# A change to a kernel

A Trainium2 kernel in Tile for eight cores. Each change is traced through the code before it is run; then its result is given, and at the end why.

## The inputs

From the reference program:

~~~python
kernel_name = 'mk_hybrid_d1_jaxref_r4_7b71c8'
~~~

The reference program's inputs, by name, type and shape, before any split over the cores:

~~~text
L0_attn_a_x: bfloat16 [8, 512, 256]
L0_attn_a_qkv_w: bfloat16 [768, 256]
L0_attn_a_qkv_b: bfloat16 [768]
L0_attn_a_out_w: bfloat16 [256, 256]
L0_attn_a_out_b: bfloat16 [256]
L0_attn_b_Wq: bfloat16 [256, 256]
L0_attn_b_Wk: bfloat16 [256, 256]
L0_attn_b_Wv: bfloat16 [256, 256]
L0_attn_b_Wo: bfloat16 [256, 256]
L0_ffn_Wq: bfloat16 [256, 256]
L0_ffn_routers: bfloat16 [255, 256]
L0_ffn_leaf_keys: bfloat16 [256, 256]
L0_ffn_leaf_values: bfloat16 [256, 256]
L0_ffn_Wout_w: bfloat16 [256, 256]
L0_ffn_Wout_b: bfloat16 [256]
~~~

## The kernel

This version passes the check below.

~~~python
import contextlib
import numpy as np
from concourse import mybir
F32 = mybir.dt.float32
BF = mybir.dt.bfloat16
ALU = mybir.AluOpType
ACT = mybir.ActivationFunctionType
ENG = mybir.EngineType
EPS = 1e-5
GROUP = [list(range(8))]
def input_shard_spec():
    return {"L0_attn_a_x": (("core_a", "core_b", "hbm"), None, None)}
def _consts():
    fold = np.zeros((128, 128), np.float32)
    for p in range(128):
        for m in range(128):
            if p // 32 == m // 32 and p % 16 == m % 16:
                fold[p, m] = 1.0
    pos = np.arange(512, dtype=np.float32)
    rates = (10000.0 ** (-(2.0 * np.arange(8, dtype=np.float32)) / 16)).astype(np.float32)
    ang = pos[None, :] * rates[:, None]
    cs = np.zeros((128, 512), np.float32)
    for p in range(128):
        j = p % 32
        cs[p] = np.cos(ang[(j % 16) // 2]) if j < 16 else np.sin(ang[(j % 16) // 2])
    return fold, cs
class K:
    def __init__(self, tc, ins, outs):
        self.tc, self.nc, self.ins, self.outs = tc, tc.nc, ins, outs
    def tp(self, dst, src):
        self.nc.tensor.transpose(dst, src, self.ident[:])
    def pm(self, shape, dtype=F32):
        return self.psM.tile(shape, dtype, name="pm", tag="pm")
    def nat(self, key, rows, eng, name):
        n = (rows + 127) // 128
        t = self.const.tile([128, n, 256], BF, name=name)
        src = self.ins[key]
        if rows % 128 == 0:
            eng.dma_start(out=t[:], in_=src[:, :].rearrange("(n p) d -> p n d", p=128))
        else:
            full = rows // 128
            self.nc.gpsimd.memset(t[:, full, :], 0.0)
            if full:
                eng.dma_start(out=t[:, 0:full, :], in_=src[0:full * 128, :].rearrange("(n p) d -> p n d", p=128))
            eng.dma_start(out=t[0:rows - full * 128, full, :], in_=src[full * 128:rows, :])
        return t
    def g_wT(self, natt, name, b0=0):
        nc = self.nc
        ps = self.pm([128, 2, 2, 128], BF)
        for c in range(2):
            for b in range(2):
                self.tp(ps[:, c, b, :], natt[:, b0 + b, c * 128:(c + 1) * 128])
        t = self.const.tile([128, 2, 256], BF, name=name)
        nc.vector.tensor_copy(t[:], ps[:].rearrange("p c b o -> p c (b o)"))
        self.W[name] = t
        yield
    def g_wslots(self, natt, b0, name, rope):
        nc = self.nc
        t = self.const.tile([128, 2, 16, 32], BF, name=name)
        self.W[name] = t
        if not rope:
            nc.gpsimd.memset(t[:, :, :, 16:32], 0.0)
        ps = self.pm([128, 2, 2, 128], BF)
        for c in range(2):
            for b in range(2):
                self.tp(ps[:, c, b, :], natt[:, b0 + b, c * 128:(c + 1) * 128])
        src = ps[:].rearrange("p c b (h j) -> p c (b h) j", j=16)
        nc.vector.tensor_copy(t[:, :, :, 0:16], src)
        if rope:
            yield
            for c in range(2):
                s2 = t[:, c, :, 0:16].rearrange("p h (i two) -> p h i two", two=2)
                d2 = t[:, c, :, 16:32].rearrange("p h (i two) -> p h i two", two=2)
                nc.vector.tensor_scalar(d2[:, :, :, 0], s2[:, :, :, 1], -1.0, None, ALU.mult)
                nc.vector.tensor_copy(d2[:, :, :, 1], s2[:, :, :, 0])
        yield
    def rstd(self, mv, n, scale):
        nc = self.nc
        v = self.small.tile([128, n], F32, name="rs_v")
        nc.gpsimd.tensor_scalar(v[:], mv[:, :, 1], EPS, float(scale), ALU.add, ALU.mult)
        r = self.small.tile([128, n], F32, name="rs_r")
        nc.gpsimd.tensor_tensor(r[:], v[:], self.neghalf[:, 0:n], ALU.pow)
        return r
    def stats(self, x, n):
        nc = self.nc
        st = self.small.tile([128, n, 6], F32, name="bn_st")
        mv = self.small.tile([128, n, 2], F32, name="bn_mv")
        for i in range(n):
            nc.vector.bn_stats(st[:, i, :], x[:, i, :])
        for i in range(n):
            nc.vector.bn_aggr(mv[:, i, :], st[:, i, :])
        return mv
    def transpose_x(self, src, name):
        ps = self.pm([128, 2, 128], BF)
        for c in range(2):
            self.tp(ps[:, c, :], src[:, c * 128:(c + 1) * 128])
        t = self.work.tile([128, 2, 128], BF, name=name)
        self.nc.vector.tensor_copy(t[:], ps[:])
        return t
    def units(self, qt, nk, qT, kT, vx, causal):
        hpb = 4 // nk if nk in (1, 2, 4) else 1
        us = [dict(qt=qt, nk=nk, qT=qT, kT=kT, vx=vx, causal=causal, hpb=hpb, sp=sp, g0=g0)
              for g0 in range(0, 4, hpb) for sp in (0, 2)]
        acc = {}
        for i, u in enumerate(us):
            u["acc"] = acc
            u["last"] = i == len(us) - 1
            u["first"] = i == 0
        return us
    def emit_s(self, u):
        nc = self.nc
        nk, hpb, qt = u["nk"], u["hpb"], u["qt"]
        s = self.psS.tile([128, 2, 512], F32, name="s", tag="s")
        u["s"] = s
        for i in range(hpb):
            for kt in range(nk):
                for b in range(2):
                    g, sl = u["g0"] + i, 32 * (u["sp"] + b)
                    c0 = (i * nk + kt) * 128
                    nc.tensor.matmul(
                        s[:, b, c0:c0 + 128],
                        lhsT=u["kT"][sl:sl + 32, g, kt * 128:(kt + 1) * 128],
                        rhs=u["qT"][sl:sl + 32, g, qt * 128:(qt + 1) * 128],
                        start=True, stop=True)
    def emit_exp(self, u):
        nc = self.nc
        nk, hpb, s = u["nk"], u["hpb"], u["s"]
        w = hpb * nk * 128
        p = self.pp.tile([128, 2, 512], BF, name="p", tag="p")
        u["p"] = p
        nc.scalar.activation(p[:, :, 0:w], s[:, :, 0:w], ACT.Exp, scale=0.25)
        if u["causal"]:
            d = p[:, :, 0:w].rearrange("p b (i k q) -> p b i k q", i=hpb, k=nk)[:, :, :, nk - 1, :]
            nc.gpsimd.affine_select(
                out=d, in_=d, pattern=[[0, 2], [0, hpb], [1, 128]], compare_op=ALU.is_ge,
                fill=0.0, base=0, channel_multiplier=-1)
    def emit_av(self, u):
        nc = self.nc
        nk, hpb, p = u["nk"], u["hpb"], u["p"]
        if "t" not in u["acc"]:
            u["acc"]["t"] = self.psA.tile([128, 16, 17], F32, name="acc", tag="acc")
        acc = u["acc"]["t"]
        for b in range(2):
            for i in range(hpb):
                h = 4 * (u["g0"] + i) + u["sp"] + b
                for kt in range(nk):
                    c0 = (i * nk + kt) * 128
                    nc.tensor.matmul(acc[:, h, :], lhsT=p[:, b, c0:c0 + 128], rhs=u["vx"][:, kt, h, :],
                                     start=(kt == 0), stop=(kt == nk - 1))
    def g_attn_out(self, acc, woT, xres, res):
        nc = self.nc
        rec = self.small.tile([128, 16, 1], F32, name="rec")
        nc.vector.reciprocal(rec[:], acc[:, :, 16:17])
        at = self.work.tile([128, 256], BF, name="at")
        nc.vector.tensor_tensor(at[:].rearrange("p (h d) -> p h d", d=16), acc[:, :, 0:16],
                                rec[:].to_broadcast([128, 16, 16]), ALU.mult)
        yield
        atT = self.transpose_x(at[:], "atT")
        yield
        po = self.pm([128, 256])
        for c in range(2):
            nc.tensor.matmul(po[:], lhsT=atT[:, c, :], rhs=self.W[woT][:, c, :], start=(c == 0), stop=(c == 1))
        x1 = self.work.tile([128, 256], BF, name="x1")
        nc.vector.tensor_tensor(x1[:], po[:], xres, ALU.add)
        res.append(x1)
        yield
    def g_ffn(self, x1, out):
        nc = self.nc
        mv = self.stats(x1[:].unsqueeze(1), 1)
        r = self.rstd(mv, 1, 4.0)
        xT = self.transpose_x(x1[:], "xT")
        x1b = self.work.tile([128, 256], BF, name="x1b")
        nc.gpsimd.tensor_tensor(x1b[:], x1[:], self.wob[:], ALU.add)
        yield
        pl = self.pm([128, 256])
        for c in range(2):
            nc.tensor.matmul(pl[:], lhsT=xT[:, c, :], rhs=self.W["wgT"][:, c, :], start=(c == 0), stop=(c == 1))
        yield
        yield
        t = self.work.tile([128, 256], F32, name="tg")
        nc.scalar.activation(t[:, 0:255], pl[:, 0:255], ACT.Tanh, scale=r[:])
        lp = self.work.tile([128, 2], F32, name="lp0")
        nc.vector.tensor_scalar(lp[:, 0:1], t[:, 0:1], -1.0, 1.0, ALU.mult, ALU.add)
        nc.vector.tensor_scalar(lp[:, 1:2], t[:, 0:1], 1.0, None, ALU.add)
        for lv in range(1, 8):
            n = 1 << lv
            last = lv == 7
            nx = self.work.tile([128, n, 2], BF if last else F32, name=f"lp{lv}")
            g = t[:, n - 1:2 * n - 1]
            nc.vector.scalar_tensor_tensor(nx[:, :, 0], g, 1.0, lp[:], ALU.subtract, ALU.mult, reverse0=True)
            nc.vector.scalar_tensor_tensor(nx[:, :, 1], g, 1.0, lp[:], ALU.add, ALU.mult)
            lp = nx[:].rearrange("p n c -> p (n c)")
            if lv in (4, 6, 7):
                yield
        lpT = self.transpose_x(lp, "lpT")
        yield
        po = self.pm([128, 256])
        for c in range(2):
            nc.tensor.matmul(po[:], lhsT=lpT[:, c, :], rhs=self.W["vv"][:, c, :], start=(c == 0), stop=(c == 1))
        nc.vector.tensor_tensor(out, po[:], x1b[:], ALU.add)
        yield
    def proj(self, w, xT):
        nc = self.nc
        ps = self.pm([128, 4, 128])
        for g in range(4):
            for c in range(2):
                nc.tensor.matmul(ps[:, g, :], lhsT=w[:, c, 4 * g:4 * g + 4, :].rearrange("p h j -> p (h j)"),
                                 rhs=xT[:, c, :], start=(c == 0), stop=(c == 1))
        return ps
    def g_qkv_b(self, qt, x2):
        nc = self.nc
        mv = self.stats(x2.unsqueeze(1), 1)
        r = self.rstd(mv, 1, 1.0)
        yield
        yield
        xn = self.work.tile([128, 256], BF, name="xnb")
        nc.vector.tensor_scalar(xn[:], x2, mv[:, 0, 0:1], r[:], ALU.subtract, ALU.mult)
        yield
        xT = self.transpose_x(xn[:], "xnTb")
        yield
        csb = self.cs[:, qt * 128:(qt + 1) * 128].unsqueeze(1).to_broadcast([128, 4, 128])
        sl = slice(qt * 128, (qt + 1) * 128)
        pk = self.proj(self.W["wk_b"], xT)
        tk = self.work.tile([128, 4, 128], BF, name="tk")
        nc.vector.tensor_tensor(tk[:], pk[:], csb, ALU.mult)
        yield
        pq = self.proj(self.W["wq_b"], xT)
        nc.vector.tensor_tensor(self.qTb[:, :, sl], pq[:], csb, ALU.mult)
        yield
        pf = self.pm([128, 4, 128])
        nc.tensor.matmul(pf[:], lhsT=self.fold, rhs=tk[:], start=True, stop=True)
        nc.vector.tensor_copy(self.kTb[:, :, sl], pf[:])
        yield
        pv = self.pm([128, 256])
        for c in range(2):
            nc.tensor.matmul(pv[:], lhsT=xT[:, c, :], rhs=self.W["wv_b"][:, c, :], start=(c == 0), stop=(c == 1))
        nc.vector.tensor_copy(self.vxb[:, qt, :, 0:16], pv[:].rearrange("p (h d) -> p h d", d=16))
        yield
    def g_prep(self):
        nc, C = self.nc, self.const
        for qt in range(1, 4):
            yield from self.g_q(qt)
        yield from self.g_wT(self.wo_a, "woa")
        pvb = self.pm([128, 2])
        for c in range(2):
            nc.tensor.matmul(pvb[:, c:c + 1], lhsT=self.brow[:, 512 + c * 128:512 + (c + 1) * 128],
                             rhs=self.ones[:, 0:1], start=True, stop=True)
        vbb = C.tile([128, 2, 128], BF, name="vbb")
        nc.vector.tensor_copy(vbb[:], pvb[:].unsqueeze(2).to_broadcast([128, 2, 128]))
        yield
        pob = self.pm([128, 256])
        for c in range(2):
            nc.tensor.matmul(pob[:], lhsT=vbb[:, c, :], rhs=self.W["woa"][:, c, :], start=(c == 0), stop=(c == 1))
        oba = C.tile([128, 256], F32, name="oba")
        nc.vector.tensor_tensor(oba[:], pob[:], self.ob[:], ALU.add)
        for t in range(4):
            nc.gpsimd.tensor_tensor(self.xb[:, t, :], self.x[:, t, :], oba[:], ALU.add)
        yield
        wsum = C.tile([128, 2], F32, name="wsum")
        nc.vector.tensor_reduce(wsum[:], self.n_wq[:], mybir.AxisListType.X, ALU.add)
        wmean = C.tile([128, 2], F32, name="wmean")
        nc.vector.tensor_scalar(wmean[:], wsum[:], 1.0 / 256, None, ALU.mult)
        wqc = C.tile([128, 2, 256], BF, name="wqc")
        for b in range(2):
            nc.vector.tensor_scalar(wqc[:, b, :], self.n_wq[:, b, :], wmean[:, b:b + 1], None, ALU.subtract)
        yield from self.g_wT(self.n_rt, "rtT")
        wgT = C.tile([128, 2, 256], BF, name="wgT")
        pg = self.pm([128, 2, 256])
        for d in range(2):
            for e in range(2):
                nc.tensor.matmul(pg[:, d, :], lhsT=wqc[:, e, d * 128:(d + 1) * 128], rhs=self.W["rtT"][:, e, :],
                                 start=(e == 0), stop=(e == 1))
        nc.vector.tensor_copy(wgT[:], pg[:])
        self.W["wgT"] = wgT
        yield
        yield from self.g_wT(self.n_lv, "lvT")
        yield from self.g_wT(self.n_wo, "woT")
        vv = C.tile([128, 2, 256], BF, name="vv")
        pg = self.pm([128, 2, 256])
        for lf in range(2):
            for d in range(2):
                nc.tensor.matmul(pg[:, lf, :], lhsT=self.W["lvT"][:, d, lf * 128:(lf + 1) * 128], rhs=self.W["woT"][:, d, :],
                                 start=(d == 0), stop=(d == 1))
        nc.vector.tensor_scalar(vv[:], pg[:], 1.0 / 256, None, ALU.mult)
        self.W["vv"] = vv
        yield
        yield from self.g_wslots(self.n_bk, 0, "wk_b", True)
        yield from self.g_wslots(self.n_bq, 0, "wq_b", True)
        yield from self.g_wT(self.n_bv, "wv_b")
        yield from self.g_wT(self.n_bo, "wo_b")
    def g_q(self, qt):
        nc = self.nc
        ps = self.proj(self.W["wq_a"], self.xnT[:, :, qt * 128:(qt + 1) * 128])
        nc.vector.tensor_tensor(self.qTa[:, :, qt * 128:(qt + 1) * 128], ps[:],
                                self.bcol[:, 0:4].unsqueeze(2).to_broadcast([128, 4, 128]), ALU.add)
        yield
    def run(self):
        tc = self.tc
        with contextlib.ExitStack() as es:
            self.const = es.enter_context(tc.tile_pool(name="const", bufs=1))
            self.work = es.enter_context(tc.tile_pool(name="work", bufs=2))
            self.small = es.enter_context(tc.tile_pool(name="small", bufs=3))
            self.pp = es.enter_context(tc.tile_pool(name="pp", bufs=5))
            self.psS = es.enter_context(tc.psum_pool(name="psS", bufs=2))
            self.psA = es.enter_context(tc.psum_pool(name="psA", bufs=2))
            self.psM = es.enter_context(tc.psum_pool(name="psM", bufs=2))
            self.W = {}
            self.head()
            self.main()
    def head(self):
        tc, nc, ins, C = self.tc, self.nc, self.ins, self.const
        self.x = x = C.tile([128, 4, 256], BF, name="x")
        xin = ins["L0_attn_a_x"][0].rearrange("(t p) d -> p t d", p=128)
        nc.sync.dma_start(out=x[:, 0:2, :], in_=xin[:, 0:2, :])
        nc.scalar.dma_start(out=x[:, 2:4, :], in_=xin[:, 2:4, :])
        self.wqkv = wqkv = self.nat("L0_attn_a_qkv_w", 768, nc.sync, "wqkv")
        idt = C.tile([128, 128], BF, name="idt")
        nc.vector.memset(idt[:], 1.0)
        nc.gpsimd.affine_select(out=idt[:], in_=idt[:], pattern=[[-1, 128]], compare_op=ALU.is_equal,
                                fill=0.0, base=0, channel_multiplier=1)
        self.ident = idt[:]
        self.brow = brow = C.tile([1, 768], BF, name="brow")
        nc.scalar.dma_start(out=brow[:], in_=ins["L0_attn_a_qkv_b"][:].unsqueeze(0))
        self.neghalf = C.tile([128, 4], F32, name="neghalf")
        nc.vector.memset(self.neghalf[:], -0.5)
        epsc = C.tile([128, 1], F32, name="epsc")
        nc.vector.memset(epsc[:], EPS)
        bslot = C.tile([1, 2, 16, 32], BF, name="bslot")
        nc.vector.memset(bslot[:], 0.0)
        self.ones = C.tile([1, 128], BF, name="ones")
        nc.vector.memset(self.ones[:], 1.0)
        self.wo_a = self.nat("L0_attn_a_out_w", 256, nc.sync, "wo_a")
        self.ob = C.tile([128, 256], BF, name="ob")
        nc.sync.dma_start(out=self.ob[:], in_=ins["L0_attn_a_out_b"][:].partition_broadcast(128))
        self.n_wq = self.nat("L0_ffn_Wq", 256, nc.sync, "n_wq")
        self.n_rt = self.nat("L0_ffn_routers", 255, nc.sync, "n_rt")
        self.n_lv = self.nat("L0_ffn_leaf_values", 256, nc.sync, "n_lv")
        self.n_wo = self.nat("L0_ffn_Wout_w", 256, nc.sync, "n_wo")
        self.wob = C.tile([128, 256], BF, name="wob")
        nc.sync.dma_start(out=self.wob[:], in_=ins["L0_ffn_Wout_b"][:].partition_broadcast(128))
        self.n_bk = self.nat("L0_attn_b_Wk", 256, nc.sync, "n_bk")
        self.n_bq = self.nat("L0_attn_b_Wq", 256, nc.sync, "n_bq")
        self.n_bv = self.nat("L0_attn_b_Wv", 256, nc.sync, "n_bv")
        self.n_bo = self.nat("L0_attn_b_Wo", 256, nc.sync, "n_bo")
        fold, cs = _consts()
        self.cs = C.tile([128, 512], F32, name="cs")
        nc.sync.dma_start(out=self.cs[:], in_=nc.inline_tensor(cs, name="c_cs")[:, :])
        foldt = C.tile([128, 128], BF, name="foldt")
        nc.gpsimd.dma_start(out=foldt[:], in_=nc.inline_tensor(fold, name="c_fold")[:, :])
        self.fold = foldt[:]
        self.vxa = C.tile([128, 4, 16, 17], BF, name="vxa")
        self.vxb = C.tile([128, 4, 16, 17], BF, name="vxb")
        for g in (self.g_wslots(wqkv, 2, "wk_a", False), self.g_wslots(wqkv, 0, "wq_a", False)):
            for _ in g:
                pass
        nc.gpsimd.memset(self.vxa[:, :, :, 16:17], 1.0)
        nc.gpsimd.memset(self.vxb[:, :, :, 16:17], 1.0)
        mv = self.stats(x, 4)
        sd = self.small.tile([128, 4], F32, name="sd")
        nc.scalar.activation(sd[:], mv[:, :, 1], ACT.Sqrt, bias=epsc[:])
        r = self.small.tile([128, 4], F32, name="r0")
        nc.vector.reciprocal(r[:], sd[:])
        xn = C.tile([128, 4, 256], BF, name="xn")
        for t in range(4):
            eng = nc.gpsimd if t == 2 else nc.vector
            eng.tensor_scalar(xn[:, t, :], x[:, t, :], mv[:, t, 0:1], r[:, t:t + 1], ALU.subtract, ALU.mult)
        nc.vector.tensor_copy(bslot[:, :, :, 0:16], brow[:, 0:512].rearrange("p (t h j) -> p t h j", t=2, j=16))
        pb = self.pm([128, 8])
        bsl = bslot[:].rearrange("p t h j -> p (t h j)")
        for i in range(8):
            nc.tensor.matmul(pb[:, i:i + 1], lhsT=bsl[:, i * 128:(i + 1) * 128], rhs=self.ones[:, 0:1], start=True, stop=True)
        self.bcol = C.tile([128, 8], F32, name="bcol")
        nc.vector.tensor_copy(self.bcol[:], pb[:])
        self.xnT = xnT = C.tile([128, 2, 512], BF, name="xnT")
        for c in range(2):
            ps = self.pm([128, 4, 128], BF)
            for t in (0, 1, 3, 2):
                self.tp(ps[:, t, :], xn[:, t, c * 128:(c + 1) * 128])
            if c == 0:
                nc.vector.tensor_copy(xnT[:, c, :], ps[:].rearrange("p t q -> p (t q)"))
            else:
                nc.scalar.copy(xnT[:, c, :], ps[:].rearrange("p t q -> p (t q)"))
        self.qTa = C.tile([128, 4, 512], BF, name="qTa")
        self.kTa = C.tile([128, 4, 512], BF, name="kTa")
        self.qTb = C.tile([128, 4, 512], BF, name="qTb")
        self.kTb = C.tile([128, 4, 512], BF, name="kTb")
        self.xb = C.tile([128, 4, 256], F32, name="xb")
        def kproj(g, eng):
            ps = self.pm([128, 512])
            for c in range(2):
                nc.tensor.matmul(ps[:], lhsT=self.W["wk_a"][:, c, 4 * g:4 * g + 4, :].rearrange("p h j -> p (h j)"),
                                 rhs=xnT[:, c, :], start=(c == 0), stop=(c == 1))
            bc = self.bcol[:, 4 + g:5 + g]
            if eng is nc.scalar:
                nc.scalar.activation(self.kTa[:, g, :], ps[:], ACT.Identity, bias=bc)
            else:
                nc.vector.tensor_scalar(self.kTa[:, g, :], ps[:], bc, None, ALU.add)
        kproj(0, nc.scalar)
        for _ in self.g_q(0):
            pass
        kproj(1, nc.scalar)
        self.kproj = kproj
    def g_head2(self):
        nc = self.nc
        self.kproj(2, nc.vector)
        yield
        self.kproj(3, nc.vector)
        yield
        yield from self.g_wT(self.wqkv, "wv_a", 4)
        for t in range(4):
            pv = self.pm([128, 256])
            for c in range(2):
                nc.tensor.matmul(pv[:], lhsT=self.xnT[:, c, t * 128:(t + 1) * 128], rhs=self.W["wv_a"][:, c, :],
                                 start=(c == 0), stop=(c == 1))
            nc.vector.tensor_copy(self.vxa[:, t, :, 0:16], pv[:].rearrange("p (h d) -> p h d", d=16))
            yield
    def main(self):
        tc, nc, C = self.tc, self.nc, self.const
        A = [self.units(qt, 4, self.qTa, self.kTa, self.vxa, False) for qt in range(4)]
        B = [self.units(qt, qt + 1, self.qTb, self.kTb, self.vxb, True) for qt in range(4)]
        x2 = C.tile([128, 4, 256], BF, name="x2")
        every = [C.tile([128, 8, 256], BF, name=f"every{i}") for i in range(4)]
        out = self.outs[0]
        done = set()
        def chain_a(qt):
            res = []
            yield from self.g_attn_out(A[qt][0]["acc"]["t"], "woa", self.xb[:, qt, :], res)
            yield from self.g_ffn(res[0], x2[:, qt, :])
            yield from self.g_qkv_b(qt, x2[:, qt, :])
            done.add(qt)
        def chain_b(qt):
            res = []
            y = self.work.tile([128, 256], BF, name="y")
            yield from self.g_attn_out(B[qt][0]["acc"]["t"], "wo_b", x2[:, qt, :], res)
            yield from self.g_ffn(res[0], y[:])
            self.cc.remote_dma_broadcast_einops(every[qt][:], y[:], remote_sem=self.recv[qt], repeat="R p f -> S p R f")
            self.cc.wait_inc(self.recv[qt], 16, acquire=[every[qt][:]])
            nc.sync.dma_start(out=out[:, qt * 128:(qt + 1) * 128, :].rearrange("r p d -> p r d"), in_=every[qt][:])
            yield
        U = [u for a in A for u in a] + [u for b in B for u in b]
        LAG = 2
        chains = []
        def advance(gen_index):
            while len(chains) > gen_index:
                try:
                    next(chains[gen_index])
                    return
                except StopIteration:
                    chains.pop(gen_index)
        def drain(gen):
            for _ in gen:
                pass
        pend = []
        def av():
            u = pend.pop(0)
            self.emit_av(u)
            if u["last"]:
                chains.append((chain_b if u["causal"] else chain_a)(u["qt"]))
        with tc.collective(replica_groups=GROUP, shared_outs=[e[:] for e in every], sems=4) as cc:
            self.cc, self.recv = cc, cc.sems
            with tc.manual_schedule(engines={ENG.PE, ENG.Activation, ENG.DVE}):
                self.emit_s(U[0])
                self.emit_s(U[1])
                h2 = self.g_head2()
                prep = self.g_prep()
                chains.append(prep)
                for i, u in enumerate(U):
                    self.emit_exp(u)
                    pend.append(u)
                    if h2 is not None:
                        for _ in range(3):
                            if next(h2, "end") == "end":
                                h2 = None
                                break
                    elif len(pend) > LAG:
                        av()
                        while len(pend) > LAG and i < 8:
                            av()
                    if h2 is None:
                        advance(0)
                    if i + 2 < len(U):
                        n = U[i + 2]
                        if n["first"] and n["causal"]:
                            while n["qt"] not in done:
                                advance(0)
                        self.emit_s(n)
                    if h2 is None:
                        advance(1 if len(chains) > 1 else 0)
                while pend:
                    av()
                while chains:
                    advance(0)
def kernel(tc, ins, outs):
    K(tc, ins, outs).run()
~~~

## The check

Each version is built for the chip and then run in the instruction-level simulator with its race detector on. The run must end, and the outputs must be finite and agree with the reference within bounds. A version can fail by a data race, a semaphore race, a deadlock, NaN or inf, wrong values, a read of memory that it has not written, or a refusal by the build. The simulator fills memory that was never written with NaN and refuses most reads of bytes that still belong to an earlier tile. Tile gives a tile its slot at its first write; tiles of one tag take their slots in the order in which the code first writes them, while other ready work may be reordered; a deadlock over slots is found when the kernel is built. The race detector takes semaphore waits and drains, with what follows from them, as order. Queue order serves between TensorE's matmuls and transposes, except in the row-tile case below; on another engine it does not order a compute instruction's write after an earlier compute instruction's read, whatever the distance. It also counts as data races, when nothing orders them, two engines on one PSUM bank and 32-partition quadrant, reads included; two matmuls from different row tiles of one tiling mode into one bank and quadrant; and two Pool instructions in which different Q7 cores both read or both write the same 16 partitions, the cores being counted from each operand's start partition. A wait on an engine's compute instruction covers its earlier compute instructions. Most reads of SBUF or PSUM bytes last written under another tensor's name are refused, padding included.

## Change 1, to the kernel above

~~~diff
--- before.py
+++ after.py
@@ -11,19 +11,13 @@
 def input_shard_spec():
     return {"L0_attn_a_x": (("core_a", "core_b", "hbm"), None, None)}
 def _consts():
-    fold = np.zeros((128, 128), np.float32)
-    for p in range(128):
-        for m in range(128):
-            if p // 32 == m // 32 and p % 16 == m % 16:
-                fold[p, m] = 1.0
+    mask = np.zeros((128, 8), np.float32)
+    mask[np.arange(128), np.arange(128) // 16] = 1.0
     pos = np.arange(512, dtype=np.float32)
     rates = (10000.0 ** (-(2.0 * np.arange(8, dtype=np.float32)) / 16)).astype(np.float32)
     ang = pos[None, :] * rates[:, None]
-    cs = np.zeros((128, 512), np.float32)
-    for p in range(128):
-        j = p % 32
-        cs[p] = np.cos(ang[(j % 16) // 2]) if j < 16 else np.sin(ang[(j % 16) // 2])
-    return fold, cs
+    row = ang[(np.arange(128) % 16) // 2]
+    return mask, np.stack([np.cos(row), np.sin(row)], axis=1).astype(np.float32)
 class K:
     def __init__(self, tc, ins, outs):
         self.tc, self.nc, self.ins, self.outs = tc, tc.nc, ins, outs
@@ -44,42 +38,31 @@
                 eng.dma_start(out=t[:, 0:full, :], in_=src[0:full * 128, :].rearrange("(n p) d -> p n d", p=128))
             eng.dma_start(out=t[0:rows - full * 128, full, :], in_=src[full * 128:rows, :])
         return t
-    def g_wT(self, natt, name, b0=0):
+    def g_wT(self, natt, name, b0=0, eng=None):
         nc = self.nc
         ps = self.pm([128, 2, 2, 128], BF)
         for c in range(2):
             for b in range(2):
                 self.tp(ps[:, c, b, :], natt[:, b0 + b, c * 128:(c + 1) * 128])
         t = self.const.tile([128, 2, 256], BF, name=name)
-        nc.vector.tensor_copy(t[:], ps[:].rearrange("p c b o -> p c (b o)"))
+        src = ps[:].rearrange("p c b o -> p c (b o)")
+        if eng is nc.scalar:
+            nc.scalar.copy(t[:], src)
+        else:
+            nc.vector.tensor_copy(t[:], src)
         self.W[name] = t
         yield
-    def g_wslots(self, natt, b0, name, rope):
-        nc = self.nc
-        t = self.const.tile([128, 2, 16, 32], BF, name=name)
-        self.W[name] = t
-        if not rope:
-            nc.gpsimd.memset(t[:, :, :, 16:32], 0.0)
-        ps = self.pm([128, 2, 2, 128], BF)
-        for c in range(2):
-            for b in range(2):
-                self.tp(ps[:, c, b, :], natt[:, b0 + b, c * 128:(c + 1) * 128])
-        src = ps[:].rearrange("p c b (h j) -> p c (b h) j", j=16)
-        nc.vector.tensor_copy(t[:, :, :, 0:16], src)
-        if rope:
-            yield
-            for c in range(2):
-                s2 = t[:, c, :, 0:16].rearrange("p h (i two) -> p h i two", two=2)
-                d2 = t[:, c, :, 16:32].rearrange("p h (i two) -> p h i two", two=2)
-                nc.vector.tensor_scalar(d2[:, :, :, 0], s2[:, :, :, 1], -1.0, None, ALU.mult)
-                nc.vector.tensor_copy(d2[:, :, :, 1], s2[:, :, :, 0])
-        yield
-    def rstd(self, mv, n, scale):
-        nc = self.nc
-        v = self.small.tile([128, n], F32, name="rs_v")
-        nc.gpsimd.tensor_scalar(v[:], mv[:, :, 1], EPS, float(scale), ALU.add, ALU.mult)
+    def rot(self, name):
+        nc, w = self.nc, self.W[name]
+        t = self.const.tile([128, 2, 256], BF, name=name + "_r")
+        s2 = w[:].rearrange("p c (i two) -> p c i two", two=2)
+        d2 = t[:].rearrange("p c (i two) -> p c i two", two=2)
+        nc.gpsimd.tensor_scalar(d2[:, :, :, 0], s2[:, :, :, 1], -1.0, None, ALU.mult)
+        nc.gpsimd.tensor_copy(d2[:, :, :, 1], s2[:, :, :, 0])
+        self.W[name + "_r"] = t
+    def rstd(self, mv, n):
         r = self.small.tile([128, n], F32, name="rs_r")
-        nc.gpsimd.tensor_tensor(r[:], v[:], self.neghalf[:, 0:n], ALU.pow)
+        self.nc.gpsimd.tensor_scalar(r[:], mv[:, :, 1], EPS, -0.5, ALU.add, ALU.pow)
         return r
     def stats(self, x, n):
         nc = self.nc
@@ -97,10 +80,9 @@
         t = self.work.tile([128, 2, 128], BF, name=name)
         self.nc.vector.tensor_copy(t[:], ps[:])
         return t
-    def units(self, qt, nk, qT, kT, vx, causal):
-        hpb = 4 // nk if nk in (1, 2, 4) else 1
-        us = [dict(qt=qt, nk=nk, qT=qT, kT=kT, vx=vx, causal=causal, hpb=hpb, sp=sp, g0=g0)
-              for g0 in range(0, 4, hpb) for sp in (0, 2)]
+    def units(self, qt, nk, qm, kT, vx, causal):
+        kts = [qt] + list(range(qt)) if causal else list(range(nk))
+        us = [dict(qt=qt, qm=qm, kT=kT, vx=vx, causal=causal, kt=kt, g=g) for kt in kts for g in range(2)]
         acc = {}
         for i, u in enumerate(us):
             u["acc"] = acc
@@ -108,45 +90,30 @@
             u["first"] = i == 0
         return us
     def emit_s(self, u):
-        nc = self.nc
-        nk, hpb, qt = u["nk"], u["hpb"], u["qt"]
-        s = self.psS.tile([128, 2, 512], F32, name="s", tag="s")
-        u["s"] = s
-        for i in range(hpb):
-            for kt in range(nk):
-                for b in range(2):
-                    g, sl = u["g0"] + i, 32 * (u["sp"] + b)
-                    c0 = (i * nk + kt) * 128
-                    nc.tensor.matmul(
-                        s[:, b, c0:c0 + 128],
-                        lhsT=u["kT"][sl:sl + 32, g, kt * 128:(kt + 1) * 128],
-                        rhs=u["qT"][sl:sl + 32, g, qt * 128:(qt + 1) * 128],
-                        start=True, stop=True)
+        nc, qt, kt, g = self.nc, u["qt"], u["kt"], u["g"]
+        u["s"] = s = self.psS.tile([128, 2, 512], F32, name="s", tag="s")
+        for b in range(2):
+            h = 8 * g + 4 * b
+            nc.tensor.matmul(s[:, b, :], lhsT=u["kT"][:, g, kt * 128:(kt + 1) * 128],
+                             rhs=u["qm"][:, h:h + 4, qt * 128:(qt + 1) * 128], start=True, stop=True)
     def emit_exp(self, u):
         nc = self.nc
-        nk, hpb, s = u["nk"], u["hpb"], u["s"]
-        w = hpb * nk * 128
-        p = self.pp.tile([128, 2, 512], BF, name="p", tag="p")
-        u["p"] = p
-        nc.scalar.activation(p[:, :, 0:w], s[:, :, 0:w], ACT.Exp, scale=0.25)
-        if u["causal"]:
-            d = p[:, :, 0:w].rearrange("p b (i k q) -> p b i k q", i=hpb, k=nk)[:, :, :, nk - 1, :]
-            nc.gpsimd.affine_select(
-                out=d, in_=d, pattern=[[0, 2], [0, hpb], [1, 128]], compare_op=ALU.is_ge,
-                fill=0.0, base=0, channel_multiplier=-1)
+        u["p"] = p = self.pp.tile([128, 8, 128], BF, name="p", tag="p")
+        nc.scalar.activation(p[:].rearrange("p h q -> p (h q)"), u["s"][:].rearrange("p b c -> p (b c)"), ACT.Exp, scale=0.25)
+        if u["causal"] and u["kt"] == u["qt"]:
+            for b in range(2):
+                d = p[:, 4 * b:4 * b + 4, :]
+                nc.gpsimd.affine_select(out=d, in_=d, pattern=[[0, 4], [1, 128]], compare_op=ALU.is_ge,
+                                        fill=0.0, base=0, channel_multiplier=-1)
     def emit_av(self, u):
         nc = self.nc
-        nk, hpb, p = u["nk"], u["hpb"], u["p"]
         if "t" not in u["acc"]:
             u["acc"]["t"] = self.psA.tile([128, 16, 17], F32, name="acc", tag="acc")
         acc = u["acc"]["t"]
-        for b in range(2):
-            for i in range(hpb):
-                h = 4 * (u["g0"] + i) + u["sp"] + b
-                for kt in range(nk):
-                    c0 = (i * nk + kt) * 128
-                    nc.tensor.matmul(acc[:, h, :], lhsT=p[:, b, c0:c0 + 128], rhs=u["vx"][:, kt, h, :],
-                                     start=(kt == 0), stop=(kt == nk - 1))
+        for i in range(8):
+            h = 8 * u["g"] + i
+            nc.tensor.matmul(acc[:, h, :], lhsT=u["p"][:, i, :], rhs=u["vx"][:, u["kt"], h, :],
+                             start=u["first"] and i == 0, stop=u["last"] and i == 7)
     def g_attn_out(self, acc, woT, xres, res):
         nc = self.nc
         rec = self.small.tile([128, 16, 1], F32, name="rec")
@@ -167,7 +134,7 @@
     def g_ffn(self, x1, out):
         nc = self.nc
         mv = self.stats(x1[:].unsqueeze(1), 1)
-        r = self.rstd(mv, 1, 4.0)
+        r = self.rstd(mv, 1)
         xT = self.transpose_x(x1[:], "xT")
         x1b = self.work.tile([128, 256], BF, name="x1b")
         nc.gpsimd.tensor_tensor(x1b[:], x1[:], self.wob[:], ALU.add)
@@ -199,18 +166,27 @@
             nc.tensor.matmul(po[:], lhsT=lpT[:, c, :], rhs=self.W["vv"][:, c, :], start=(c == 0), stop=(c == 1))
         nc.vector.tensor_tensor(out, po[:], x1b[:], ALU.add)
         yield
-    def proj(self, w, xT):
-        nc = self.nc
-        ps = self.pm([128, 4, 128])
-        for g in range(4):
-            for c in range(2):
-                nc.tensor.matmul(ps[:, g, :], lhsT=w[:, c, 4 * g:4 * g + 4, :].rearrange("p h j -> p (h j)"),
-                                 rhs=xT[:, c, :], start=(c == 0), stop=(c == 1))
+    def masked(self, dst, src, engines):
+        d = dst.rearrange("p (g j) n -> p g j n", j=8)
+        for j in range(8):
+            e = engines[j % len(engines)]
+            if e is self.nc.scalar:
+                e.mul(d[:, :, j, :], src, self.mask[:, j:j + 1])
+            else:
+                e.tensor_scalar(d[:, :, j, :], src, self.mask[:, j:j + 1], None, ALU.mult)
+    def rope_proj(self, w, xT):
+        nc = self.nc
+        ps = self.pm([128, 2, 2, 128])
+        for i, name in enumerate((w, w + "_r")):
+            for g in range(2):
+                for c in range(2):
+                    nc.tensor.matmul(ps[:, i, g, :], lhsT=self.W[name][:, c, g * 128:(g + 1) * 128],
+                                     rhs=xT[:, c, :], start=(c == 0), stop=(c == 1))
         return ps
     def g_qkv_b(self, qt, x2):
         nc = self.nc
         mv = self.stats(x2.unsqueeze(1), 1)
-        r = self.rstd(mv, 1, 1.0)
+        r = self.rstd(mv, 1)
         yield
         yield
         xn = self.work.tile([128, 256], BF, name="xnb")
@@ -218,18 +194,19 @@
         yield
         xT = self.transpose_x(xn[:], "xnTb")
         yield
-        csb = self.cs[:, qt * 128:(qt + 1) * 128].unsqueeze(1).to_broadcast([128, 4, 128])
         sl = slice(qt * 128, (qt + 1) * 128)
-        pk = self.proj(self.W["wk_b"], xT)
-        tk = self.work.tile([128, 4, 128], BF, name="tk")
+        csb = self.cs[:, :, sl].unsqueeze(2).to_broadcast([128, 2, 2, 128])
+        pk = self.rope_proj("wk_b", xT)
+        tk = self.work.tile([128, 2, 2, 128], BF, name="tk")
         nc.vector.tensor_tensor(tk[:], pk[:], csb, ALU.mult)
-        yield
-        pq = self.proj(self.W["wq_b"], xT)
-        nc.vector.tensor_tensor(self.qTb[:, :, sl], pq[:], csb, ALU.mult)
-        yield
-        pf = self.pm([128, 4, 128])
-        nc.tensor.matmul(pf[:], lhsT=self.fold, rhs=tk[:], start=True, stop=True)
-        nc.vector.tensor_copy(self.kTb[:, :, sl], pf[:])
+        nc.vector.tensor_tensor(self.kTb[:, :, sl], tk[:, 0, :, :], tk[:, 1, :, :], ALU.add)
+        yield
+        pq = self.rope_proj("wq_b", xT)
+        tq = self.work.tile([128, 2, 2, 128], BF, name="tq")
+        nc.vector.tensor_tensor(tq[:], pq[:], csb, ALU.mult)
+        qr = self.work.tile([128, 2, 128], BF, name="qr")
+        nc.vector.tensor_tensor(qr[:], tq[:, 0, :, :], tq[:, 1, :, :], ALU.add)
+        self.masked(self.qTb[:, :, sl], qr[:], [nc.vector, nc.vector, nc.gpsimd])
         yield
         pv = self.pm([128, 256])
         for c in range(2):
@@ -238,8 +215,6 @@
         yield
     def g_prep(self):
         nc, C = self.nc, self.const
-        for qt in range(1, 4):
-            yield from self.g_q(qt)
         yield from self.g_wT(self.wo_a, "woa")
         pvb = self.pm([128, 2])
         for c in range(2):
@@ -270,7 +245,7 @@
             for e in range(2):
                 nc.tensor.matmul(pg[:, d, :], lhsT=wqc[:, e, d * 128:(d + 1) * 128], rhs=self.W["rtT"][:, e, :],
                                  start=(e == 0), stop=(e == 1))
-        nc.vector.tensor_copy(wgT[:], pg[:])
+        nc.vector.tensor_scalar(wgT[:], pg[:], 0.5, None, ALU.mult)
         self.W["wgT"] = wgT
         yield
         yield from self.g_wT(self.n_lv, "lvT")
@@ -284,15 +259,22 @@
         nc.vector.tensor_scalar(vv[:], pg[:], 1.0 / 256, None, ALU.mult)
         self.W["vv"] = vv
         yield
-        yield from self.g_wslots(self.n_bk, 0, "wk_b", True)
-        yield from self.g_wslots(self.n_bq, 0, "wq_b", True)
+        for n, w in (("wk_b", self.n_bk), ("wq_b", self.n_bq)):
+            yield from self.g_wT(w, n)
+            self.rot(n)
         yield from self.g_wT(self.n_bv, "wv_b")
         yield from self.g_wT(self.n_bo, "wo_b")
-    def g_q(self, qt):
-        nc = self.nc
-        ps = self.proj(self.W["wq_a"], self.xnT[:, :, qt * 128:(qt + 1) * 128])
-        nc.vector.tensor_tensor(self.qTa[:, :, qt * 128:(qt + 1) * 128], ps[:],
-                                self.bcol[:, 0:4].unsqueeze(2).to_broadcast([128, 4, 128]), ALU.add)
+    def g_q(self, t0, n, engines):
+        nc = self.nc
+        sl = slice(t0 * 128, (t0 + n) * 128)
+        q = self.work.tile([128, 2, n * 128], BF, name=f"q{n}")
+        for g in range(2):
+            ps = self.pm([128, n * 128])
+            for c in range(2):
+                nc.tensor.matmul(ps[:], lhsT=self.W["wq_a"][:, c, g * 128:(g + 1) * 128], rhs=self.xnT[:, c, sl],
+                                 start=(c == 0), stop=(c == 1))
+            nc.vector.tensor_scalar(q[:, g, :], ps[:], self.bcol[:, g:g + 1], None, ALU.add)
+        self.masked(self.qTa[:, :, sl], q[:], engines)
         yield
     def run(self):
         tc = self.tc
@@ -314,21 +296,25 @@
         nc.sync.dma_start(out=x[:, 0:2, :], in_=xin[:, 0:2, :])
         nc.scalar.dma_start(out=x[:, 2:4, :], in_=xin[:, 2:4, :])
         self.wqkv = wqkv = self.nat("L0_attn_a_qkv_w", 768, nc.sync, "wqkv")
+        junk = C.tile([128, 512], BF, name="junk")
+        nc.vector.memset(junk[:], 0.0)
         idt = C.tile([128, 128], BF, name="idt")
         nc.vector.memset(idt[:], 1.0)
         nc.gpsimd.affine_select(out=idt[:], in_=idt[:], pattern=[[-1, 128]], compare_op=ALU.is_equal,
                                 fill=0.0, base=0, channel_multiplier=1)
         self.ident = idt[:]
+        mask, cs = _consts()
+        self.mask = C.tile([128, 8], F32, name="mask")
+        nc.scalar.dma_start(out=self.mask[:], in_=nc.inline_tensor(mask, name="c_mask")[:, :])
         self.brow = brow = C.tile([1, 768], BF, name="brow")
         nc.scalar.dma_start(out=brow[:], in_=ins["L0_attn_a_qkv_b"][:].unsqueeze(0))
-        self.neghalf = C.tile([128, 4], F32, name="neghalf")
-        nc.vector.memset(self.neghalf[:], -0.5)
-        epsc = C.tile([128, 1], F32, name="epsc")
-        nc.vector.memset(epsc[:], EPS)
-        bslot = C.tile([1, 2, 16, 32], BF, name="bslot")
-        nc.vector.memset(bslot[:], 0.0)
         self.ones = C.tile([1, 128], BF, name="ones")
         nc.vector.memset(self.ones[:], 1.0)
+        warm = self.small.tile([128, 1], F32, name="warm")
+        nc.scalar.activation(warm[:], junk[:, 0:1], ACT.Exp)
+        pw = self.pm([128, 512])
+        for i in range(8):
+            nc.tensor.matmul(pw[:], lhsT=junk[:, 0:128], rhs=junk[:], start=True, stop=True)
         self.wo_a = self.nat("L0_attn_a_out_w", 256, nc.sync, "wo_a")
         self.ob = C.tile([128, 256], BF, name="ob")
         nc.sync.dma_start(out=self.ob[:], in_=ins["L0_attn_a_out_b"][:].partition_broadcast(128))
@@ -342,70 +328,49 @@
         self.n_bq = self.nat("L0_attn_b_Wq", 256, nc.sync, "n_bq")
         self.n_bv = self.nat("L0_attn_b_Wv", 256, nc.sync, "n_bv")
         self.n_bo = self.nat("L0_attn_b_Wo", 256, nc.sync, "n_bo")
-        fold, cs = _consts()
-        self.cs = C.tile([128, 512], F32, name="cs")
-        nc.sync.dma_start(out=self.cs[:], in_=nc.inline_tensor(cs, name="c_cs")[:, :])
-        foldt = C.tile([128, 128], BF, name="foldt")
-        nc.gpsimd.dma_start(out=foldt[:], in_=nc.inline_tensor(fold, name="c_fold")[:, :])
-        self.fold = foldt[:]
+        self.cs = C.tile([128, 2, 512], F32, name="cs")
+        nc.sync.dma_start(out=self.cs[:], in_=nc.inline_tensor(cs, name="c_cs")[:, :, :])
         self.vxa = C.tile([128, 4, 16, 17], BF, name="vxa")
         self.vxb = C.tile([128, 4, 16, 17], BF, name="vxb")
-        for g in (self.g_wslots(wqkv, 2, "wk_a", False), self.g_wslots(wqkv, 0, "wq_a", False)):
-            for _ in g:
-                pass
         nc.gpsimd.memset(self.vxa[:, :, :, 16:17], 1.0)
         nc.gpsimd.memset(self.vxb[:, :, :, 16:17], 1.0)
         mv = self.stats(x, 4)
-        sd = self.small.tile([128, 4], F32, name="sd")
-        nc.scalar.activation(sd[:], mv[:, :, 1], ACT.Sqrt, bias=epsc[:])
-        r = self.small.tile([128, 4], F32, name="r0")
-        nc.vector.reciprocal(r[:], sd[:])
+        r = self.rstd(mv, 4)
         xn = C.tile([128, 4, 256], BF, name="xn")
         for t in range(4):
-            eng = nc.gpsimd if t == 2 else nc.vector
-            eng.tensor_scalar(xn[:, t, :], x[:, t, :], mv[:, t, 0:1], r[:, t:t + 1], ALU.subtract, ALU.mult)
-        nc.vector.tensor_copy(bslot[:, :, :, 0:16], brow[:, 0:512].rearrange("p (t h j) -> p t h j", t=2, j=16))
-        pb = self.pm([128, 8])
-        bsl = bslot[:].rearrange("p t h j -> p (t h j)")
-        for i in range(8):
-            nc.tensor.matmul(pb[:, i:i + 1], lhsT=bsl[:, i * 128:(i + 1) * 128], rhs=self.ones[:, 0:1], start=True, stop=True)
-        self.bcol = C.tile([128, 8], F32, name="bcol")
+            nc.vector.tensor_scalar(xn[:, t, :], x[:, t, :], mv[:, t, 0:1], r[:, t:t + 1], ALU.subtract, ALU.mult)
+        for name, b0 in (("wk_a", 2), ("wq_a", 0)):
+            for _ in self.g_wT(wqkv, name, b0, nc.scalar):
+                pass
+        pb = self.pm([128, 2])
+        for i in range(2):
+            nc.tensor.matmul(pb[:, i:i + 1], lhsT=brow[:, i * 128:(i + 1) * 128], rhs=self.ones[:, 0:1], start=True, stop=True)
+        self.bcol = C.tile([128, 2], F32, name="bcol")
         nc.vector.tensor_copy(self.bcol[:], pb[:])
         self.xnT = xnT = C.tile([128, 2, 512], BF, name="xnT")
         for c in range(2):
             ps = self.pm([128, 4, 128], BF)
-            for t in (0, 1, 3, 2):
+            for t in range(4):
                 self.tp(ps[:, t, :], xn[:, t, c * 128:(c + 1) * 128])
             if c == 0:
                 nc.vector.tensor_copy(xnT[:, c, :], ps[:].rearrange("p t q -> p (t q)"))
             else:
                 nc.scalar.copy(xnT[:, c, :], ps[:].rearrange("p t q -> p (t q)"))
-        self.qTa = C.tile([128, 4, 512], BF, name="qTa")
-        self.kTa = C.tile([128, 4, 512], BF, name="kTa")
-        self.qTb = C.tile([128, 4, 512], BF, name="qTb")
-        self.kTb = C.tile([128, 4, 512], BF, name="kTb")
+        self.qTa = C.tile([128, 16, 512], BF, name="qTa")
+        self.kTa = C.tile([128, 2, 512], BF, name="kTa")
+        self.qTb = C.tile([128, 16, 512], BF, name="qTb")
+        self.kTb = C.tile([128, 2, 512], BF, name="kTb")
         self.xb = C.tile([128, 4, 256], F32, name="xb")
-        def kproj(g, eng):
+        for _ in self.g_q(0, 1, [nc.vector, nc.gpsimd, nc.vector, nc.vector]):
+            pass
+        for g in range(2):
             ps = self.pm([128, 512])
             for c in range(2):
-                nc.tensor.matmul(ps[:], lhsT=self.W["wk_a"][:, c, 4 * g:4 * g + 4, :].rearrange("p h j -> p (h j)"),
+                nc.tensor.matmul(ps[:], lhsT=self.W["wk_a"][:, c, g * 128:(g + 1) * 128],
                                  rhs=xnT[:, c, :], start=(c == 0), stop=(c == 1))
-            bc = self.bcol[:, 4 + g:5 + g]
-            if eng is nc.scalar:
-                nc.scalar.activation(self.kTa[:, g, :], ps[:], ACT.Identity, bias=bc)
-            else:
-                nc.vector.tensor_scalar(self.kTa[:, g, :], ps[:], bc, None, ALU.add)
-        kproj(0, nc.scalar)
-        for _ in self.g_q(0):
-            pass
-        kproj(1, nc.scalar)
-        self.kproj = kproj
+            nc.scalar.copy(self.kTa[:, g, :], ps[:])
     def g_head2(self):
         nc = self.nc
-        self.kproj(2, nc.vector)
-        yield
-        self.kproj(3, nc.vector)
-        yield
         yield from self.g_wT(self.wqkv, "wv_a", 4)
         for t in range(4):
             pv = self.pm([128, 256])
@@ -414,6 +379,7 @@
                                  start=(c == 0), stop=(c == 1))
             nc.vector.tensor_copy(self.vxa[:, t, :, 0:16], pv[:].rearrange("p (h d) -> p h d", d=16))
             yield
+        yield from self.g_q(1, 3, [nc.vector, nc.vector, nc.gpsimd])
     def main(self):
         tc, nc, C = self.tc, self.nc, self.const
         A = [self.units(qt, 4, self.qTa, self.kTa, self.vxa, False) for qt in range(4)]
~~~

### Trace

1. Hunks in order.
 - `_consts`: `fold` goes; `mask` [128,8] arrives; `cs` becomes [128,2,512].
 - `g_wT` gains `eng`; `g_wslots` goes; `rot` writes `wk_b_r` and `wq_b_r`.
 - `rstd` becomes one Pool `tensor_scalar` (add, pow); the factor 4.0 moves to `wgT` as 0.5.
 - `units`, `emit_s`, `emit_exp`, `emit_av`: one unit is one key tile times 8 heads; `acc` gets one `start` and one `stop`.
 - `proj` goes; `masked` and `rope_proj` arrive; `g_qkv_b` drops the fold matmul.
 - `g_prep` loses the three `g_q` calls; `g_q` takes a range of tiles and moves to the end of `g_head2`.
 - `head`: `junk`, `warm`, `pw`, the mask load, `bcol` [128,2], `qTa`/`qTb` [128,16,512], `kTa`/`kTb` [128,2,512], no k bias.

2. Head layout. `h = 8 * g + 4 * b`, `rhs=u["qm"][:, h:h + 4, ...]`. `masked` views dst as "p (g j) n", so slot 8g+j is `src[:, g, :]` times `mask[:, j]`, and the mask is 1 only where p//16 == j. K group g holds head 8g+p//16 on partition p. A 128-row contraction therefore leaves only head 8g+j. Column block i of `s[:, b, :]` is head 8g+4b+i, which lands in `p[:, 4b+i, :]`, and `emit_av` reads `p[:, i, :]` for `h = 8 * u["g"] + i`. At g=1, i=6: b=1, block 2, head 14 on both sides.

3. Is the matmul legal? Output `s[:, b, :]` is 512 fp32, exactly one bank; rhs streams 4×128 = 512 columns; lhsT is [128,128] bf16. The ranks differ (2-D output, 3-D rhs), while the old fold matmul had matching ranks. The element counts agree. The builder's rule on rank is not printed, so a small doubt remains.

4. `acc` accumulation. The tile is 16·17·4 = 1088 bytes, in one bank. `start=u["first"] and i == 0` fires on head 0 of the first unit. Is head 5 of that unit added onto stale data? The Trainium skill's PSUM page says that `first_mm` clears the bits of the whole 2 KiB bank over the written quadrants, and that a later matmul without it overwrites where the bit is clear. The output spans 128 partitions, so every quadrant is cleared. Heads 1-7, then 8-15 in the second unit (same kt, g=1), overwrite on first touch and add afterwards. No other start falls in that bank: `psA` has two one-bank slots and every tile's units are popped in order. `stop` marks only the last matmul; the page gives `last_mm` no effect. The order closes the question.

5. Banks: psS 2×2, psA 2, psM 2 makes 8. The largest `pm` tile is `rope_proj` at 512 fp32 = 2 KiB, so it fits.

6. K bias removed. q·bk is the same for every key of one query, so softmax removes it. Q bias: `brow[:, i*128:...]` for i=0,1 gives `bcol` by feature on partition p of group i, matching `q[:, g, :]`. The v bias still comes from `brow[512:]`.

7. RoPE. `rot` fills even columns with −odd and odd columns with +even, as the old slot code did. `row = ang[(p % 16) // 2]` matches pair (p%16)//2. `csb` is [128,2,1→2,128] against `pk` [128,i,g,n]: i=0 takes cos, i=1 takes sin. K and q are each summed explicitly, where formerly both slot halves met a folded k. Same product, with one extra bf16 rounding on q. `rot` runs on Pool with SBUF operands; `W["wk_b_r"]` is set when prep resumes after `g_wT`.

8. Norms. Formerly r = (4(var+eps))^-0.5 for the FFN; now r doubles and `wgT` is halved, exactly. The head and `g_qkv_b` used scale 1 or Sqrt plus reciprocal, giving the same value. `mv[:, :, 1]` for n=4 is [128,4], r is [128,4]. Pool already ran pow as `tensor_tensor`; the immediate form touches only SBUF.

9. Causal mask. The first kt is qt, so the diagonal gets `affine_select` with q − p ≥ 0 over pattern [[0,4],[1,128]], twice for b. Later units have kt < qt and need no mask. Counts for B are 2, 4, 6, 8 units.

10. Emission order of `g_head2`: wT, four V tiles, one q step, so 6 yields. i=0 and i=1 take three each; i=2 ends it. `emit_s(U[8])` (qt=1) comes at i=6, after `g_q(1, 3, ...)` wrote tiles 1-3 at i=1. V is written before the first `av` at i=3.

11. Does `chain_a(0)` overtake prep? Prep now has 12 yields: two per trip from i=2, the twelfth at i=7, and at i=8 it ends. `U[7]` is popped at i=9, where the chain starts. All of `W` and `xb` exist by then.

12. Slot deadlock on `acc`. Each chain's first step (the read of `acc`) must precede the first write of the tile two later. `chain_a` has 3+8+7 = 18 yields. First steps: A0 at i=9, A1 i=17, A2 i=25, A3 i=33. First writes: A2 i=18, A3 i=26, B0 i=34, B1 i=36. At i=36 `U[38]` needs qt 2, so the while loop finishes A2 and the final advance gives `chain_b(0)` its first step; B2's write is at i=40. At i=42 `U[44]` needs qt 3; A3 is finished and `chain_b(1)` gets its first step; B3's write is at i=46. Every read comes earlier in emission, and the while loops always find a chain.

13. psM. `pl` is held over two yields while the other chain may take two or more `pm` tiles. If the second waits for `pl`, it waits for the tanh, which comes no later than the next trip. That tanh stands behind `emit_exp`, whose `s` was emitted two trips before, and needs only older results. No cycle. Only two chains are ever partly run, so the `work` pool with two buffers suffices.

14. Races and unwritten reads. All Pool operands start at partition 0, so each core keeps its own 16 partitions. In `masked`, Vector and Pool write disjoint j slots. `pw` and `warm` are written and never read, from `junk` that was zeroed. `mask` is loaded before use through Tile's dependency. `neghalf`, `epsc`, `fold` and `kproj` have no readers left.

15. SBUF. The q tiles grow by 24 KiB, the k tiles shrink by 4 KiB; the large constants (q 32, `every` 16, `xb`, `cs`, `wqkv` and weights) stay far from 208 KiB.

16. Forecast. The riskiest new access is the accumulation with a single start, closed by `start=u["first"] and i == 0` together with the bank-wide clearing. The residual doubt is the builder's view of the rank mismatch in `emit_s` or of the pow immediate. No fault was found; a pass is expected.

Verdict before the run: it passes the check (chance of passing: 84 in 100).

### Result

The version was refused by the build.

~~~text
AssertionError: tensor_scalar on nc.gpsimd: op0=add and op1=pow must each be one of bypass, add, subtract, mult, max, min, is_equal, is_gt, is_ge, is_le, is_lt, the Pool engine's TENSOR_SCALAR op set (neuron-cc: NCC_IXCG966 "Instruction engine check failed (Pool)"; a bit-vector op pair is a Vector-engine-only form there, NCC_IBIR766). not_equal and the bit-vector ops run on nc.vector.tensor_scalar; divide, pow, mod and abs_max on neither engine's tensor_scalar
~~~

## Trying a fix

The build refuses a Pool `tensor_scalar` with op0=add and op1=pow: pow is outside the listed set for that instruction, and the message bars it on Vector too. The only such line is in `rstd`: `self.nc.gpsimd.tensor_scalar(r[:], mv[:, :, 1], EPS, -0.5, ALU.add, ALU.pow)`, first reached from `head` with n=4. The change fused the former add/mult and the separate pow into it and dropped `neghalf`. The old kernel's Pool `tensor_tensor` with `ALU.pow` passed the build. The repair can supply add by `tensor_scalar`, then pow by `tensor_tensor` against a tile of -0.5, four columns wide for n=4. Mending `rstd` serves all three callers and keeps the halved `wgT`. The other Pool `tensor_scalar` calls, in `rot` and `masked`, use mult, which is listed.

~~~diff
--- before.py
+++ after.py
@@ -63,5 +63,7 @@
     def rstd(self, mv, n):
         r = self.small.tile([128, n], F32, name="rs_r")
-        self.nc.gpsimd.tensor_scalar(r[:], mv[:, :, 1], EPS, -0.5, ALU.add, ALU.pow)
+        v = self.small.tile([128, n], F32, name="rs_v")
+        self.nc.gpsimd.tensor_scalar(v[:], mv[:, :, 1], EPS, None, ALU.add)
+        self.nc.gpsimd.tensor_tensor(r[:], v[:], self.neghalf[:, 0:n], ALU.pow)
         return r
     def stats(self, x, n):
@@ -311,4 +313,6 @@
         self.ones = C.tile([1, 128], BF, name="ones")
         nc.vector.memset(self.ones[:], 1.0)
+        self.neghalf = C.tile([128, 4], F32, name="neghalf")
+        nc.vector.memset(self.neghalf[:], -0.5)
         warm = self.small.tile([128, 1], F32, name="warm")
         nc.scalar.activation(warm[:], junk[:, 0:1], ACT.Exp)
~~~

Both Pool instructions now use operations the build has accepted or lists, and `neghalf` is written before its first reader. The value stays (var + EPS)^-0.5. Space grows by 16 bytes of constants, padded to 32, and three small `rs_v` slots, which is negligible. The refusal came early in `head`, so later novelties remain untested: the flat output against a 3-D `rhs` in `emit_s`, and the single `start` on `acc`. These carry most of the remaining risk. Chance of passing: 82 in 100.

The patched version passed the check.

The run confirms that the build accepts the split `rstd`, and that the matmul in `emit_s` and the single `start` on `acc` pass the check; the patched version was not run on a chip. The patch cures the fault. It gives up only the one-instruction form of `rstd`, and the halved `wgT` stays. In `head`, the earlier Sqrt activation and `reciprocal` would also do, but `g_ffn` and `g_qkv_b` would still need mending.

## Why change 1 failed

An ALU op is legal per instruction and engine, not per engine alone. The rule comes from the build's message; shapes and values play no part. Before the change the lines were safe because pow ran only in a Pool `tensor_tensor`, with its exponent read from a constant tile, and the Pool `tensor_scalar` in `rstd` did just add and mult.

On a chip. The build refuses this version, so no program exists and nothing reaches a chip.

The trace in hindsight. Step 8 went wrong. It said "Pool already ran pow as `tensor_tensor`; the immediate form touches only SBUF" and so checked memory and shape, assuming that an op accepted in one instruction is accepted in another on the same engine. The passing kernel kept a constant tile solely to supply the exponent as a tensor, although an immediate would have been shorter. That tile was a clue to a restriction, though the code does not state the op list. Step 16 named "the pow immediate" as a residual doubt but gave it little weight. Step 14 noted that `neghalf` had lost its readers without asking why it existed.

Step 10's count holds. `g_head2` yields six times: one from `g_wT`, four V tiles, one from `g_q`. Step 3's rank doubt did not stop the patched version, which keeps that matmul and passed.

To carry over. When a change fuses two instructions or moves an ALU op such as pow to another instruction, check that op against the set allowed for that instruction on that engine, and ask why a constant tile it deletes was there.
